# A change to a kernel

A Trainium2 kernel in raw Bass. Each change is traced through the code before it is run; then its result is given, and at the end why.

## The inputs

From the reference program:

~~~python
kernel_name = 'mk_flamingo_gated_d1_seqx_r4_f1eb8e'
~~~

The reference program's inputs, by name, type and shape:

~~~text
x: float32 [4, 1024, 256]
ctx_1024: float32 [4, 77, 256]
mask_Bx1xSxS2_if1: int32 [4, 1, 1024, 77]
g_xattn: float32 [1]
g_ffn: float32 [1]
L0_xattn_w_q: float32 [256, 256]
L0_xattn_b_q: float32 [256]
L0_xattn_w_k: float32 [256, 256]
L0_xattn_b_k: float32 [256]
L0_xattn_w_v: float32 [256, 256]
L0_xattn_b_v: float32 [256]
L0_xattn_w_o: float32 [256, 256]
L0_xattn_b_o: float32 [256]
L0_ffn_gate_w: float32 [4, 256]
L0_ffn_eg: float32 [4, 688, 256]
L0_ffn_eu: float32 [4, 688, 256]
L0_ffn_ed: float32 [4, 256, 688]
L0_ffn_sg: float32 [688, 256]
L0_ffn_su: float32 [688, 256]
L0_ffn_sd: float32 [256, 688]
~~~

## The kernel

This version passes the check below. Parts that the changes do not touch are left out, as marked.

~~~python
import concourse.bass as bass
from concourse import mybir
from contextlib import ExitStack
fp32 = mybir.dt.float32
f32r = mybir.dt.float32r
i32 = mybir.dt.int32
u8 = mybir.dt.uint8
ALU = mybir.AluOpType
ACT = mybir.ActivationFunctionType
AX = mybir.AxisListType
P = 128
B, S, H = 4, 1024, 256
SK = 77
NH, DH = 16, 16
N = B * S
NT = N // P
UT = 2
NU = NT // UT
UB = NU // B
KC = H // P
HH = NH // 2
HW = HH * SK
CH = 5
PW = CH * P
# ... lines 25 to 30 stand in the diff
FH = FF // 2
GU_CUTS = ((0, 512), (512, 1024), (1024, 2 * FF))
GUB = len(GU_CUTS)
FT = FF - (FC - 1) * P
LO_AT = P // 2
NS = (N * TOPK + E * (P - 1)) // P
PASSES = ((0, 0), (0, 1), (1, 0))
XR = 6
NE = N * TOPK // P
EG = 8
# ... lines 41 to 47 left out
def pair_chunk(pair):
    return pair * 2 * SK // P
def value_pieces():
    for m in range(KC):
        for hh in range(HH):
            k = 0
            while k < SK:
                row = hh * SK + k
                n = min(SK - k, P - row % P)
# ... lines 57 to 70 left out
def flamingo(nc, x, ctx_in, mask, g_x, g_f, w_q, b_q, w_k, b_k, w_v, b_v, w_o, b_o,
# ... lines 72 to 79 left out
    AT = [SB0, SB0 + E * GU1 + GAP]
# ... lines 81 to 88 left out
    ident = rest.sb("ident", [P, P])
# ... lines 90 to 94 left out
def load_matrix(eng, v, raw, s_raw, q):
    n, kind = q // 3, "gud"[q % 3]
    src = v["e" + kind][n]
    if kind == "d":
        eng.dma_start(raw[:, 0:KC * FF].rearrange("p (c i) -> p c i", i=FF),
                      src.rearrange("(c p) i -> p c i", p=P)).then_inc(s_raw, 16)
    else:
        full = (FC - 1) * P
        eng.dma_start(raw[:, 0:(FC - 1) * H].rearrange("p (c h) -> p c h", h=H),
                      src[0:full, :].rearrange("(c p) h -> p c h", p=P)).then_inc(s_raw, 16)
        eng.dma_start(raw[0:FF - full, (FC - 1) * H:FC * H], src[full:FF, :]).then_inc(s_raw, 16)
def routed(nc, v, sem, place, banks):
    ident, wgu, wd, expert_of, slots, slot_id = (v[k] for k in (
        "ident", "wgu", "wd", "expert_of", "slots", "slot_id"))
# ... lines 109 to 114 left out
    get_at, add_at = ([sb(f"{n}_at{k}", [P, 1], i32) for k in range(2)] for n in ("get", "add"))
# ... lines 116 to 149 left out
    def on_gpsimd(pool, s_rows_out):
        gather = gathers(pool)
        def add(j, k):
# ... lines 153 to 158 left out
            pool.indirect_dma_start(out, bass.IndirectOffsetOnAxis(add_at[k][:, :], 0),
                                    yout[k][:, :], None, compute_op=ALU.add).then_inc(s_add, 16)
        gather(2, 0)
        for j in range(2):
# ... lines 163 to 166 left out
            add(j, j)
        with pool.Fori(1, (NS - 3) // 2) as h:
            for k in range(2):
                gather(2 * h + k + 3, 1 - k)
                add(2 * h + k, k)
        for j in range((NS - 3) // 2 * 2, NS):
            if j + 3 < NS:
                gather(j + 3, 1 - j % 2)
            add(j, j % 2)
        pool.wait_ge(s_add, 16 * NS)
    def x_high(act):
        def x_hi(j):
            act.wait_ge(s_xT, j + 1)
            wait(act, s_gu, j)
            act.activation(fxT[0][:, :, :], p_x[:, 0:KC * P].rearrange("p (c t) -> p c t", t=P),
                           ACT.Copy).then_inc(s_xhi, 1)
        return x_hi
    def on_scalar(act, down_high):
        x_hi = x_high(act)
        def step(j, k):
# ... lines 187 to 198 left out
            act.activation(hT[0][:, 0:4, :], p_h[0][:, :].rearrange("p (c t) -> p c t", t=P), ACT.Copy)
            act.activation(hT[0][:, 4:FC, :], p_h[1][:, 0:2 * P].rearrange("p (c t) -> p c t", t=P),
                           ACT.Copy).then_inc(s_hhi, 1)
# ... lines 202 to 204 left out
    def x_low(dve):
        def x_lo(j):
            dve.wait_ge(s_xhi, j + 1)
            nc.vector.tensor_tensor(fxT[1][:, :, :], p_x[:, 0:KC * P].rearrange("p (c t) -> p c t", t=P),
                                    fxT[0][:, :, :], ALU.subtract).then_inc(s_xlo, 1)
# ... lines 210 to 212 left out
    def on_vector(dve, down_low):
        x_lo = x_low(dve)
        def result(j, k):
            dve.wait_ge(s_y, j + 1)
            wait(dve, s_add, 16 * (j - 1))
            nc.vector.tensor_scalar(yout[k][:, :], p_y[:, 0:H], slots[:, bass.ds(j, 1)], None,
                                    ALU.mult).then_inc(s_yo, 1)
        def step(j, k):
# ... lines 221 to 223 left out
            nc.vector.tensor_tensor(hid[:, 0:FF], p_gu[:, FF:2 * FF], sil[:, :], ALU.mult).then_inc(s_hid, 1)
            nc.vector.tensor_tensor(hid[:, (FC - 1) * P + LO_AT:(FC - 1) * P + LO_AT + FT],
                                    p_gu[:, 2 * FF - FT:2 * FF], sil[:, FF - FT:FF], ALU.mult).then_inc(s_dup, 1)
# ... lines 227 to 236 left out
            nc.vector.tensor_tensor(hT[1][:, 0:4, :], p_h[0][:, :].rearrange("p (c t) -> p c t", t=P),
                                    hT[0][:, 0:4, :], ALU.subtract)
            nc.vector.tensor_tensor(hT[1][:, 4, :], p_h[1][:, 0:P], hT[0][:, 4, :], ALU.subtract)
            nc.vector.tensor_tensor(hT[0][LO_AT:P, FC - 1, :], p_h[1][LO_AT:P, P:2 * P],
                                    hT[0][LO_AT:P, FC - 1, :], ALU.subtract).then_inc(s_hlo, 1)
# ... lines 242 to 245 left out
    def rows_T(pe):
        def x_T(j, k):
            pe.wait_ge(s_gat[k], 16 * (j // 2 + 1))
            wait(pe, s_xlo, j)
            for c in range(KC):
                last = nc.tensor.transpose(p_x[:, c * P:(c + 1) * P], xin[k][:, c * P:(c + 1) * P], ident[:, :])
            last.then_inc(s_xT, 1)
        return x_T
    def on_tensor(pe):
# ... lines 255 to 276 left out
        def hidden_T(j):
            pe.wait_ge(s_hid, j + 1)
            wait(pe, s_hlo, j)
            for c in range(FC):
                if c == FC - 1:
                    pe.wait_ge(s_dup, j + 1)
                last = nc.tensor.transpose(p_h[c // 4][:, (c % 4) * P:(c % 4 + 1) * P], hid[:, c * P:(c + 1) * P],
                                           ident[:, :])
# ... lines 285 to 314 left out
def attend_share_route(nc, v):
    ident, tgf, xf, out, AT, GU1, WD1, rest = (v[k] for k in ("ident", "tgf", "xf", "out", "AT", "GU1", "WD1", "rest"))
# ... lines 317 to 323 left out
    with st:
# ... lines 325 to 335 left out
        vblk = sb("vblk", [P, 2, KC * HH, 2 * DH])
# ... lines 337 to 345 left out
        kTs = [sb(f"kT_{s}", [P, KC, B * SK], f32r) for s in ("hi", "lo")]
        xnT = sb("xnT", [P, 2, KC, UT * P])
        sb = Home(nc, AT[3], AT[3] + 2 * WD1).sb
        vall = sb("vall", [SK, B, H])
        wq = sb("wq", [P, KC, H])
        wo = sb("wo", [P, KC, H])
        kT = sb("kT", [P, KC, B * SK])
        mask_in = sb("mask_in", [P, 2, UT, SK], i32)
# ... lines 354 to 367 left out
        ctx_sb = pro.sb("ctx_sb", [SK, B, H])
        pro = Home(nc, rest.at, rest.at + 6144)
        hT = [sb("shT_hi", [P, FC, UT * P], f32r)]
        ctxT = pro.sb("ctxT", [P, KC, B * SK])
        wk = pro.sb("wk", [P, KC, H])
# ... lines 373 to 375 left out
        bv = pro.sb("bv", [SK, H])
        gw_sb = pro.sb("gw_sb", [E, H])
# ... lines 378 to 386 left out
        gwT = sb("gwT", [P, KC, CG])
        bk = sb("bk", [P, KC])
# ... lines 389 to 392 left out
        blind = sb("blind", [P, 2, UT, SK], i32)
# ... lines 394 to 434 left out
        p_s = ps("p_s", [P, 4, 512])
        p_t = ps("p_t", [P, 512])
        p_m = ps("p_m", [P, 512])
        p_f = [ps(f"p_f{k}", [P, 512]) for k in range(2)]
        s_ctx, s_wk, s_wv, s_wq, s_wo, s_gw, s_bias, s_tgb, s_init = (sem(n) for n in (
            "s_ctx", "s_wk", "s_wv", "s_wq", "s_wo", "s_gw", "s_bias", "s_tgb", "s_init"))
# ... lines 441 to 447 left out
        (s_id, s_own, s_zero, s_vzero, s_wpad, s_tail, s_const, s_ctxps, s_ctxT, s_gwps, s_gwT, s_kps, s_kT,
         s_khi, s_klo, s_vps, s_vall, s_kbhi, s_kblo, s_kbnext, s_tg, s_tgh, s_bog, s_z) = (sem(n) for n in (
             "s_id s_own s_zero s_vzero s_wpad s_tail s_const s_ctxps s_ctxT s_gwps s_gwT s_kps s_kT "
             "s_khi s_klo s_vps s_vall s_kbhi s_kblo s_kbnext s_tg s_tgh s_bog s_z").split())
# ... lines 452 to 466 left out
        late = routed(nc, v, sem, {"ring": ring, "rows": (rows_at_home, rows_at_home + 16384)},
                      (p_s[:, 0:GUB, :].rearrange("p b n -> p (b n)"), p_m, p_f, p_t))
# ... lines 469 to 480 left out
        def cols(ap, n=UT):
            return ap.rearrange("p (c t) -> p c t", c=n)
        wide_f = [p_f[0], p_s[:, 2, :], p_s[:, 3, :], p_f[1]]
        def bank_at(use, n):
            return wide_f[use % 4] if n >= LATE else p_f[use % 2]
# ... lines 486 to 489 left out
        def e_bank(G):
            if G >= LAST3 + 2 * len(GU):
                return (p_t, p_s[:, 3, :])[(G - LAST3) % 2]
            if G >= LAST3:
                return (p_s[:, 0, :], p_s[:, 1, :], p_t, p_f[0], p_s[:, 2, :])[(G - LAST3) % 5]
            return p_s[:, G % 2, :]
# ... lines 496 to 500 left out
        def w_pieces(w, k, j, c0, cn, bank):
            whole = min(cn, FC - 1 - c0) * P
            if c0 + cn < FC:
                yield w[:, k, j * SGU + c0 * P:j * SGU + c0 * P + whole], bank[:, 0:whole]
            elif j == 0:
                yield w[:, k, c0 * P:FF], bank[:, 0:FF - c0 * P]
            else:
                yield w[:, k, SGU + c0 * P:SGU + c0 * P + whole], bank[:, 0:whole]
                yield w[:, k, LAST_UP:LAST_UP + FT], bank[:, whole:whole + FT]
# ... lines 510 to 521 left out
        def e_part(G, s):
            e, kind, k, c0, cn = e_group(G)
            bank = e_bank(G)
            if kind == "d":
                return (ewd[s][:, e * FC + c0:e * FC + c0 + cn, :],
                        bank[:, 0:cn * H].rearrange("p (c h) -> p c h", h=H))
            o = 0 if kind == "g" else FF
            w = min((c0 + cn) * P, FF) - c0 * P
            return ewgu[s][:, e * KC + k, o + c0 * P:o + c0 * P + w], bank[:, 0:w]
# ... lines 531 to 536 left out
        def _(sp):
            def load_x(n):
                if n >= XR:
                    sp.wait_ge(s_x1st[n % XR], 16 * (n // XR))
                    sp.wait_ge(s_xn, n - XR + 1)
                sp.dma_start(xr[:, n % XR, :, :], x_u[:, n, :, :]).then_inc(s_x[n % XR], 16)
# ... lines 543 to 545 left out
            def place_values(b, part, parts):
                sp.wait_ge(s_vall, 2)
                sp.wait_ge(s_vzero, 1)
                wait(sp, s_PV, UB * (b - 1))
                for m, hh, k0, k1, c, r0 in list(value_pieces())[part::parts]:
# ... lines 551 to 553 left out
                    sp.dma_start(vblk[r0:r0 + k1 - k0, b % 2, at, hh % 2 * DH:(hh % 2 + 1) * DH],
                                 vall[k0:k1, b, h * DH:(h + 1) * DH],
# ... lines 556 to 569 left out
            def load_x1(n):
                sp.wait_ge(s_x1st[n % XR], 16 * (n // XR + 1))
                wait(sp, s_y, n - 1)
                sp.dma_start(x1in[:, n % 2, :, :].rearrange("p t h -> p (t h)"), x1_d[n]).then_inc(s_x1in[n % 2], 16)
            def store_y(n):
                sp.wait_ge(s_y, n + 1)
                sp.dma_start(o_u[:, n, :, :], yout[:, n % 2, :, :]).then_inc(s_out[n % 2], 16)
            def expert_matrix(q):
                if q < 2:
                    sp.wait_ge(s_wtr, PER)
# ... lines 580 to 588 stand in the diff
            load_x(1)
            sp.dma_start(gw_sb[:, :], v["gate_w"]).then_inc(s_gw, 16)
            load_mask(1)
            full = (FC - 1) * P
            for k, kind in enumerate("gu"):
                src = v["s" + kind]
                sp.dma_start(raw[k][:, 0:(FC - 1) * H].rearrange("p (c h) -> p c h", h=H),
                             src[0:full, :].rearrange("(c p) h -> p c h", p=P)).then_inc(s_sraw[kind], 16)
                sp.dma_start(raw[k][0:FT, (FC - 1) * H:FC * H], src[full:FF, :]).then_inc(s_sraw[kind], 16)
            sp.dma_start(wo[:, :, :], v["w_o"].rearrange("(c p) d -> p c d", p=P)).then_inc(s_wo, 16)
            for n in range(2, 4):
                load_x(n)
# ... lines 601 to 604 left out
            def step(i):
                if i >= 1 and has(i + 3):
                    load_x(i + 3)
# ... lines 608 to 634 left out
                if i > 0 and (i - 1) // UB + 1 < B:
# ... lines 636 to 656 left out
        def _(pool):
            def rstd(n, k, s_mv, s_ve, s_pw, s_rs, s_used):
# ... lines 659 to 661 left out
                pool.tensor_tensor(rs[k][:, par, :], mv[k][:, par, :, 1], epst[:, :], ALU.add).then_inc(s_ve, 1)
                pool.tensor_tensor(nb[k][:, par, :], mv[k][:, par, :, 0], minus[:, :], ALU.mult).then_inc(s_ve, 1)
# ... lines 664 to 666 left out
                pool.tensor_tensor(nb[k][:, par, :], nb[k][:, par, :], rs[k][:, par, :], ALU.mult).then_inc(s_rs, 1)
# ... lines 668 to 671 left out
            def residual_bias(n):
# ... lines 673 to 676 left out
                pool.tensor_tensor(u, u, bog[:, :].unsqueeze(1).broadcast_to([P, UT, H]), ALU.add).then_inc(s_xb, 1)
            def normalise(n, j):
                t, m = j % 2, j // 2
                pool.wait_ge(s_rec, 4 * n + j + 1)
                pr_ = prob[n % 2][t][:, m * PW:m * PW + HW].rearrange("p (h k) -> p h k", k=SK)
                pool.tensor_tensor(pr_, pr_, rinv[:, t, m * HH:(m + 1) * HH].unsqueeze(2).broadcast_to([P, HH, SK]),
                                   ALU.mult).then_inc(s_P, 1)
            def key_block(b, s, m, done):
                return pool.tensor_tensor(
                    kblk[s][:, b % 2, m * HW:(m + 1) * HW].rearrange("p (h k) -> p h k", h=HH),
                    kTs[s][:, m, b * SK:(b + 1) * SK].unsqueeze(1).broadcast_to([P, HH, SK]),
                    own[:, :].unsqueeze(2).broadcast_to([P, HH, SK]), ALU.mult).then_inc(done, 1)
            def xn_lo(n):
# ... lines 690 to 692 left out
                pool.tensor_tensor(xns[1][:, n % 2, :, :], xin[:, n % 2, :, :], xns[0][:, n % 2, :, :],
                                   ALU.subtract).then_inc(s_xnlo, 1)
            def h_lo(n, c):
                pool.wait_ge(s_hhi, FC * n + c + 1)
                wait(pool, s_D, n)
                pool.tensor_tensor(hT[1][:, c, :], hid[:, c, :], hT[0][:, c, :], ALU.subtract).then_inc(s_hlo, 1)
            pool.memset(ident[:, :], 0.0).then_inc(s_id, 1)
            pool.memset(own[:, :], 1.0).then_inc(s_own, 1)
            pool.memset(half[:, :], -0.5).then_inc(s_const, 1)
            pool.memset(epst[:, :], EPS).then_inc(s_const, 1)
            pool.memset(minus[:, :], -1.0).then_inc(s_const, 1)
            pool.wait_ge(s_id, 1)
            pool.affine_select(out=ident[:, :], in_=ident[:, :], compare_op=ALU.not_equal, fill=1.0,
                               base=0, pattern=[[-1, P]], channel_multiplier=1).then_inc(s_id, 1)
            pool.wait_ge(s_own, 1)
            pool.affine_select(out=own[:, :], in_=own[:, :], compare_op=ALU.is_ge, fill=0.0,
                               base=0, pattern=[[-DH, HH]], channel_multiplier=1).then_inc(s_own, 1)
            pool.wait_ge(s_own, 2)
# ... lines 711 to 718 stand in the diff
                key_block(0, 1, m, s_kblo)
            rstd1(1)
            for s in range(2):
                pool.memset(swgu[s][:, :, FF:LAST_UP].bitcast(fp32), 0.0).then_inc(s_wpad, 1)
            pool.memset(gwT[:, :, :], 0.0).then_inc(s_gwT, 1)
            pool.memset(tail[:, :, :], 0.0).then_inc(s_wpad, 1)
            pool.memset(hT[0][:, FC - 1, :].bitcast(fp32), 0.0).then_inc(s_wpad, 1)
            residual_bias(0)
            pool.memset(zeros[:, :], 0.0).then_inc(s_z, 1)
            def down_tail():
                pool.wait_ge(s_wpad, 4)
                pool.wait_ge(s_sraw["d"], 16)
                src = raw[0][:, 0:KC * FF].rearrange("p (c i) -> p c i", i=FF)[:, :, FF - FT:FF]
                pool.tensor_copy(tail[:, :, 0:FT], src).then_inc(s_tail, 1)
                pool.tensor_copy(tail[:, :, LO_AT:LO_AT + FT], src).then_inc(s_tail, 1)
            def tails(e):
                q = 3 * e + 2
                pool.wait_ge(s_raw[q % 2], raw_count(q))
                if e == 0:
                    pool.wait_ge(s_wtr, PER)
                else:
                    pool.wait_ge(s_etr, PER * e)
                src = raw[q % 2][:, 0:KC * FF].rearrange("p (c i) -> p c i", i=FF)[:, :, FF - FT:FF]
                pool.tensor_copy(tail[:, :, 0:FT], src).then_inc(s_tail, 1)
                pool.tensor_copy(tail[:, :, LO_AT:LO_AT + FT], src).then_inc(s_tail, 1)
# ... lines 744 to 749 stand in the diff
                pool.wait_ge(s_xn, NU)
                for k in range(XR):
                    pool.wait_ge(s_x1st[k], 16 * len(range(k, NU, XR)))
                pool.memset(below[:, :], 1.0).then_inc(s_pool, 1)
                pool.memset(ones[:, :], 1.0).then_inc(s_consts, 1)
                for k in range(2):
                    pool.memset(fresh[k][:, :], 1.0).then_inc(s_pool, 1)
                pool.wait_ge(s_pool, 3)
                for k, n in enumerate((E, NT)):
                    pool.memset(fresh[k][:, :].rearrange("p (a b) -> p a b", b=n)[:, :, 0], 0.0).then_inc(s_consts, 1)
# ... lines 760 to 853 left out
            def row_ids(g):
# ... lines 855 to 859 left out
                pool.tensor_tensor(at_val[g % 2][:, :, 0, :], at_til[g % 2][:, :, :],
                                   id_cols[:, columns(g)].unsqueeze(2).broadcast_to(shape), ALU.mult).then_inc(s_vid, 1)
            def low_shares(g):
                shape = [P, EG, NSP]
                pool.tensor_tensor(at_val[g % 2][:, :, 2, :], at_til[g % 2][:, :, :],
                                   w_parts[1][:, columns(g)].unsqueeze(2).broadcast_to(shape),
                                   ALU.mult).then_inc(s_vlo, 1)
# ... lines 867 to 952 left out
        def _(act):
# ... lines 954 to 961 left out
            def xT_copy(n):
                act.wait_ge(s_xT, n + 1)
                wait(act, s_q, n)
                act.activation(xT[:, :, :], cols(p_m[:, :]), ACT.Copy).then_inc(s_xTc, 1)
# ... lines 966 to 972 left out
            def exps(n, j, h0=0, h1=HH):
# ... lines 974 to 978 left out
                for h in range(h0, h1):
                    hd = m * HH + h
                    col = (h % 4) * SK
                    last = act.activation(prob[n % 2][t][:, m * PW + h * SK:m * PW + (h + 1) * SK],
                                          p_s[:, 2 * t + h // 4, col:col + SK], ACT.Exp,
# ... lines 984 to 986 left out
            def t_copy(n, g):
                act.wait_ge(s_T, 5 * n + g + 1)
                wait(act, s_PV, n)
                act.activation(pT[:, 2 * g:2 * g + 2, :], cols(p_t[:, :]), ACT.Copy).then_inc(s_Tc, 1)
            def xn_copy(n):
# ... lines 992 to 994 left out
                act.activation(xnT[:, n % 2, :, :], cols(p_m[:, :]), ACT.Copy).then_inc(s_xnc, 1)
            def lg_copy(n):
                act.wait_ge(s_lg, n + 1)
                act.activation(lgT[:, n, :], p_t[:, 0:UT * P // 4], ACT.Copy).then_inc(s_lgc, 1)
            def xn_hi(n):
                act.wait_ge(s_xin[n % 2], 16 * (n // 2 + 1))
                wait(act, s_F, FC * (n - 1))
                act.activation(xns[0][:, n % 2, :, :], xin[:, n % 2, :, :], ACT.Copy).then_inc(s_xnhi, 1)
# ... lines 1003 to 1008 left out
            def h_hi(n, c):
# ... lines 1010 to 1014 left out
                act.activation(hT[0][0:r, c, :], hid[0:r, c, :], ACT.Copy).then_inc(s_hhi, 1)
            def w_hi(w):
                kind, k, c0, cn = w_group(w)
                act.wait_ge(s_wtr, w + 1)
                bank = p_f[w % 2]
                if kind == "d":
                    last = act.activation(swd[0][:, c0:c0 + cn, :], bank[:, :].rearrange("p (c h) -> p c h", h=H),
                                          ACT.Copy)
                else:
                    for dst, src in w_pieces(swgu[0], k, "gu".index(kind), c0, cn, bank):
                        last = act.activation(dst, src, ACT.Copy)
                last.then_inc(s_whi, 1)
            def e_hi(G):
# ... lines 1028 to 1038 left out
                    act.wait_ge(s_F, FC * NU)
                if G == LAST3 + 2 * len(GU):
                    act.wait_ge(s_D, NU)
                dst, src = e_part(G, 0)
                act.activation(dst, src, ACT.Copy).then_inc(s_ehi, 1)
            act.dma_start(bk[:, :], v["b_k"].rearrange("(c p) -> p c", p=P), allow_slow_non_contiguous=True).then_inc(s_bias, 16)
            act.dma_start(bq[:, :], v["b_q"].rearrange("(c p) -> p c", p=P), allow_slow_non_contiguous=True).then_inc(s_bias, 16)
            act.dma_start(bv[:, :], v["b_v"].partition_broadcast(SK)).then_inc(s_bias, 16)
            act.dma_start(tgx[:, :], v["g_x"].partition_broadcast(P), allow_slow_non_contiguous=True).then_inc(s_tgb, 16)
            act.dma_start(tgf[:, :], v["g_f"].partition_broadcast(P), allow_slow_non_contiguous=True).then_inc(s_tgb, 16)
# ... lines 1049 to 1064 stand in the diff
                exps(0, 1)
                xT_copy(1)
                w_hi(0)
                exps(0, 2)
                q_hi(1)
                exps(0, 3, 0, HH // 2)
                w_hi(1)
                w_hi(2)
                normed(2)
                exps(0, 3, HH // 2)
# ... lines 1075 to 1213 left out
            def shares_at(g):
# ... lines 1215 to 1219 left out
                for c in range(EG):
                    col = g * EG + c
                    last = act.activation(at_val[g % 2][:, c, 1, :], at_til[g % 2][:, c, :], ACT.Copy,
# ... lines 1223 to 1389 left out
        def _(dve):
            def settle():
                dve.sem_inc(s_turn, 1)
            def stats(n, src, k, s_bst, s_mv):
                for t in range(UT):
                    last = nc.vector.bn_stats(bst[k][:, t, :], src[:, t, :])
# ... lines 1396 to 1401 left out
            def stats_1(n):
                dve.wait_ge(s_x[n % XR], 16 * (n // XR + 1))
                wait(dve, s_rs1, n - 1)
                settle()
                stats(n, xr[:, n % XR, :, :], 0, s_bst1, s_mv1)
            def attended(n):
# ... lines 1408 to 1410 left out
                nc.vector.scalar_tensor_tensor(out=slot, in0=cols(p_m[:, :]), scalar=tgx[:, :], in1=slot,
                                               op0=ALU.mult, op1=ALU.add).then_inc(s_x1, 1)
            def attention_out(n):
                dve.wait_ge(s_PV, n + 1)
                wait(dve, s_Wo, n)
                nc.vector.tensor_copy(oT[:, :, :], cols(p_m[:, :])).then_inc(s_oT, 1)
            def last_t_copy(n):
# ... lines 1418 to 1420 left out
                nc.vector.tensor_copy(pT[:, 8:10, :], cols(p_t[:, :])).then_inc(s_Tc, 1)
            def normed_2(n):
# ... lines 1423 to 1426 left out
                for t in range(UT):
                    last = nc.vector.scalar_tensor_tensor(
                        out=xn[:, par, t, :], in0=xr[:, n % XR, t, :], scalar=rs[1][:, par, t:t + 1],
                        in1=nb[1][:, par, t:t + 1].broadcast_to([P, H]), op0=ALU.mult, op1=ALU.add)
# ... lines 1431 to 1437 left out
            def q_lo(n):
                dve.wait_ge(s_qhi, n + 1)
                for m in range(KC):
                    last = nc.vector.scalar_tensor_tensor(
                        out=qT[1][:, n % 2, m, :], in0=p_m[:, m * UT * P:(m + 1) * UT * P], scalar=bq[:, m:m + 1],
                        in1=qT[0][:, n % 2, m, :], op0=ALU.add, op1=ALU.subtract)
# ... lines 1444 to 1448 left out
            def half_max(n, j):
# ... lines 1450 to 1454 left out
                sc = p_s[:, 2 * t:2 * t + 2, 0:4 * SK].rearrange("p n (h k) -> p n h k", k=SK)
                shape = [P, 2, 4, SK]
# ... lines 1457 to 1467 left out
            def inner(n, c):
                bank = f_bank(n, c)
                if c < FC - 1:
                    r, up = P, bank[:, UT * P:2 * UT * P]
                else:
                    r, up = FT, bank[LO_AT:LO_AT + FT, 0:UT * P]
                dve.wait_ge(s_th, FC * n + c + 1)
                half_gate = th[0:r, (FC * n + c) % 4, :]
                nc.vector.scalar_tensor_tensor(out=half_gate, in0=half_gate, scalar=1.0, in1=bank[0:r, 0:UT * P],
                                               op0=ALU.add, op1=ALU.mult).then_inc(s_ah, 1)
# ... lines 1478 to 1480 left out
                nc.vector.tensor_tensor(hid[0:r, c, :], up, half_gate, ALU.mult).then_inc(s_hid, 1)
            def last_lo(n):
                dve.wait_ge(s_hhi, FC * (n + 1))
                nc.vector.tensor_tensor(hT[0][LO_AT:LO_AT + FT, FC - 1, :], hid[0:FT, FC - 1, :],
                                        hT[0][0:FT, FC - 1, :], ALU.subtract).then_inc(s_hlast, 1)
            def result(n):
# ... lines 1487 to 1491 left out
                nc.vector.scalar_tensor_tensor(out=yout[:, n % 2, :, :], in0=cols(d_bank(n)[:, :]),
                                               scalar=tgfh[:, :], in1=x1in[:, n % 2, :, :], op0=ALU.mult,
                                               op1=ALU.add).then_inc(s_y, 1)
            def w_lo(w):
                kind, k, c0, cn = w_group(w)
                dve.wait_ge(s_whi, w + 1)
                bank = p_f[w % 2]
                if kind == "d":
                    last = nc.vector.tensor_tensor(swd[1][:, c0:c0 + cn, :], bank[:, :].rearrange("p (c h) -> p c h", h=H),
                                                   swd[0][:, c0:c0 + cn, :], ALU.subtract)
                else:
                    j = "gu".index(kind)
                    for (dst, src), (hi, _) in zip(w_pieces(swgu[1], k, j, c0, cn, bank),
                                                   w_pieces(swgu[0], k, j, c0, cn, bank)):
                        last = nc.vector.tensor_tensor(dst, src, hi, ALU.subtract)
                last.then_inc(s_wlo, 1)
            def e_lo(G):
                dve.wait_ge(s_ehi, G + 1)
                dst, src = e_part(G, 1)
                nc.vector.tensor_tensor(dst, src, e_part(G, 0)[0], ALU.subtract).then_inc(s_elo, 1)
            def key_hi(m):
                nc.vector.tensor_tensor(
                    kblk[0][:, 0, m * HW:(m + 1) * HW].rearrange("p (h k) -> p h k", h=HH),
                    kTs[0][:, m, 0:SK].unsqueeze(1).broadcast_to([P, HH, SK]),
                    own[:, :].unsqueeze(2).broadcast_to([P, HH, SK]), ALU.mult).then_inc(s_kbhi, 1)
            nc.vector.memset(hidden[:, :], -10000.0).then_inc(s_zero, 1)
            for k in range(2):
                for t in range(UT):
# ... lines 1520 to 1542 stand in the diff
                nc.vector.tensor_tensor(vall[:, 2 * k:2 * k + 2, :], cols(p_f[k][0:SK, :]),
                                        bv[:, :].unsqueeze(1).broadcast_to([SK, 2, H]), ALU.add).then_inc(s_vall, 1)
            dve.wait_ge(s_tg, 2)
            nc.vector.tensor_scalar(bog[:, :], bog[:, :], tgx[:, :], None, ALU.mult).then_inc(s_bog, 1)
            nc.vector.tensor_scalar(tgfh[:, :], tgf[:, :], 0.5, None, ALU.mult).then_inc(s_tgh, 1)
            dve.wait_ge(s_tgh, 1)
# ... lines 1549 to 1554 stand in the diff
                half_max(0, 2)
                stats_1(2)
                w_lo(0)
                no_sight(1)
                half_max(0, 3)
                recip(0, 1)
                q_lo(1)
                recip(0, 2)
                w_lo(1)
                w_lo(2)
                half_max(1, 0)
                w_lo(3)
                stats_1(3)
# ... lines 1568 to 1588 left out
                stats_1(4)
# ... lines 1590 to 1603 left out
                stats_1(5)
# ... lines 1605 to 1616 left out
            def even_step(i):
# ... lines 1618 to 1624 left out
                if has(i + 2):
                    stats_1(i + 2)
# ... lines 1627 to 1653 left out
            def odd_step(i):
# ... lines 1655 to 1664 left out
                if has(i + 2):
                    stats_1(i + 2)
# ... lines 1667 to 1700 left out
            def first_of(dst, values, top):
                dve.wait_ge(s_consts, 4)
                link(tt(eq[:, :, :], values, top[:, :].unsqueeze(2).broadcast_to(wide), ALU.is_equal))
                link(nc.vector.tensor_tensor_scan(seen[:, :, :].rearrange("p t e -> p (t e)"), fresh[0][:, :],
                                                  eq[:, :, :].rearrange("p t e -> p (t e)"), 0.0, ALU.mult, ALU.add))
                link(nc.vector.scalar_tensor_tensor(out=dst[:, :, :], in0=seen[:, :, :], scalar=1.0, in1=eq[:, :, :],
                                                    op0=ALU.is_equal, op1=ALU.mult))
            def below_top():
# ... lines 1709 to 1712 left out
                lg = p_s[:, 0:2, :].rearrange("p b (t s) -> p (b t) s", s=CG)[:, :, 0:E]
                link(nc.vector.tensor_reduce(top1[:, :], lg, AX.X, ALU.max))
                tt(ex[:, :, :], lg, top1[:, :].unsqueeze(2).broadcast_to(wide), ALU.subtract).then_inc(s_p, 1)
            def probabilities():
                dve.wait_ge(s_ex, 1)
                link(nc.vector.tensor_reduce(den[:, :], pr[:, :, :], AX.X, ALU.add))
                link(nc.vector.reciprocal(den[:, :], den[:, :]))
                link(tt(pr[:, :, :], pr[:, :, :], den[:, :].unsqueeze(2).broadcast_to(wide), ALU.mult))
                link(nc.vector.tensor_reduce(top1[:, :], pr[:, :, :], AX.X, ALU.max))
            def without_first():
                link(nc.vector.scalar_tensor_tensor(out=left[:, :, :], in0=pick[0][:, :, :], scalar=-2.0,
                                                    in1=pr[:, :, :], op0=ALU.mult, op1=ALU.add))
                link(nc.vector.tensor_reduce(top2[:, :], left[:, :, :], AX.X, ALU.max))
            def chosen():
                link(tt(sel[:, :, :].rearrange("p e t -> p t e"), pick[0][:, :, :], pick[1][:, :, :], ALU.add))
            def ranks():
                link(nc.vector.tensor_tensor_scan(cum[:, :, :].rearrange("p e t -> p (e t)"), fresh[1][:, :],
                                                  sel[:, :, :].rearrange("p e t -> p (e t)"), 0.0, ALU.mult, ALU.add))
                nc.vector.tensor_copy(total[:, :], cum[:, :, NT - 1]).then_inc(s_tot, 1)
            def shares():
                link(nc.vector.scalar_tensor_tensor(out=den[:, :], in0=top1[:, :], scalar=1e-20, in1=top2[:, :],
                                                    op0=ALU.add, op1=ALU.add))
                link(nc.vector.reciprocal(den[:, :], den[:, :]))
            def weights():
                for k, top in enumerate((top1, top2)):
                    link(nc.vector.scalar_tensor_tensor(out=weight[:, k, :], in0=top[:, :], scalar=tgf[:, :],
                                                        in1=den[:, :], op0=ALU.mult, op1=ALU.mult))
                w_cols = weight[:, :, :].rearrange("p k t -> p (k t)")
                link(nc.vector.tensor_copy(w_parts[0][:, :], w_cols))
                link(tt(w_parts[1][:, :], w_cols, w_parts[0][:, :], ALU.subtract))
                dve.sem_inc(s_weights, 1)
            def counts():
                dve.wait_ge(s_base, 1)
                link(nc.vector.tensor_copy(base[:, :], p_t[:, 0:E]))
                link(ts(count[:, :], p_t[:, E:2 * E], float(P - 1), None, ALU.add))
# ... lines 1748 to 1751 left out
            def starts():
                nc.vector.memset(start[:, 0:1], 0.0).then_inc(s_zero, 1)
                dve.wait_ge(s_zero, 10)
                for e in range(1, E):
                    link(tt(start[:, e:e + 1], start[:, e - 1:e], padded[:, e - 1:e], ALU.add))
                link(nc.vector.scalar_tensor_tensor(out=base[:, :], in0=base[:, :], scalar=-1.0, in1=start[:, :],
                                                    op0=ALU.add, op1=ALU.add))
            def numbered():
                link(tt(cum[:, :, :], cum[:, :, :], base[:, :].unsqueeze(2).broadcast_to([P, E, NT]), ALU.add))
            def position(k):
                link(tt(ttmp[:, :, :], pick[k][:, :, :], cum[:, :, :].rearrange("p e t -> p t e"), ALU.mult))
                link(nc.vector.tensor_reduce(posf[:, k * NT:(k + 1) * NT], ttmp[:, :, :], AX.X, ALU.add))
# ... lines 1764 to 1769 left out
            def experts_of_tiles():
# ... lines 1771 to 1773 left out
                for e in range(2, E):
                    link(ts(hit[:, :], tile_at[:, :], start[0:1, e:e + 1], None, ALU.is_ge))
                    link(tt(te[:, :], te[:, :], hit[:, :], ALU.add))
# ... lines 1777 to 1792 left out
            def table():
                dve.wait_ge(s_spread, PIECES)
                ts(spare[:, :], p_m[:, 0:NS], 0.0, row_at[:, :], ALU.is_equal, ALU.mult).then_inc(s_table, 1)
                nc.vector.tensor_copy(slots[:, :], p_m[:, NSP:NSP + NS]).then_inc(s_table, 1)
                dve.wait_ge(s_table, 2)
                nc.vector.scalar_tensor_tensor(out=slot_id[:, :], in0=p_m[:, 0:NS], scalar=float(N), in1=spare[:, :],
                                               op0=ALU.add, op1=ALU.add).then_inc(s_table, 1)
                tt(slots[:, :], p_m[:, 2 * NSP:2 * NSP + NS], slots[:, :], ALU.add).then_inc(s_table, 1)
# ... lines 1801 to 1948 left out
        def _(pe):
            def x_T(n):
# ... lines 1951 to 1953 left out
                for k in range(KC):
                    for t in range(UT):
                        last = nc.tensor.transpose(p_m[:, (k * UT + t) * P:(k * UT + t + 1) * P],
                                                   xh[:, t, k * P:(k + 1) * P], ident[:, :])
# ... lines 1958 to 1965 left out
            def scores(n, j):
                t, m = j % 2, j // 2
                b = n // UB
                wait(pe, s_exp, 4 * n + j - 1)
                if j == 0:
                    pe.wait_ge(s_qlo, n + 1)
                if b == 0:
                    pe.wait_ge(s_kbhi, m + 1)
                    pe.wait_ge(s_kblo, m + 1)
                else:
                    pe.wait_ge(s_kbnext, 4 * b)
                for q, (x, w) in enumerate(PASSES):
                    for k in range(2):
                        c0 = m * HW + k * 4 * SK
                        rows = slice(k * P // 2, (k + 1) * P // 2)
                        last = nc.tensor.matmul(p_s[:, 2 * t + k, 0:4 * SK], qT[x][rows, n % 2, m, t * P:(t + 1) * P],
                                                kblk[w][rows, b % 2, c0:c0 + 4 * SK], start=(q == 0), stop=(q == 2))
                last.then_inc(s_S, 1)
            def prob_T(n, g):
                pe.wait_ge(s_P, 4 * n + (2 if g < 2 else 4))
                wait(pe, s_Tc, 5 * n + g)
                if n == 0 and g == 0:
                    pe.wait_ge(s_gwT, 2)
                if g == 0:
                    wait(pe, s_lgc, n - 1)
                for k in range(2):
                    for t in range(UT):
                        c = 2 * g + k
                        last = nc.tensor.transpose(p_t[:, (k * UT + t) * P:(k * UT + t + 1) * P],
                                                   prob[n % 2][t][:, c * P:(c + 1) * P], ident[:, :])
                last.then_inc(s_T, 1)
            def prob_v(n):
# ... lines 1998 to 2002 left out
                for m in range(KC):
                    for k in range(2):
                        for pair in range(HH // 2):
                            d0 = pair * 2 * DH
                            last = nc.tensor.matmul(p_m[d0:d0 + 2 * DH, m * UT * P:(m + 1) * UT * P],
                                                    vblk[:, b % 2, (m * (HH // 2) + pair) * 2 + k, :],
# ... lines 2009 to 2020 left out
            def xn_T(n):
# ... lines 2022 to 2024 left out
                for k in range(KC):
                    for t in range(UT):
                        last = nc.tensor.transpose(p_m[:, (k * UT + t) * P:(k * UT + t + 1) * P],
                                                   xn[:, n % 2, t, k * P:(k + 1) * P], ident[:, :])
                last.then_inc(s_xnT, 1)
            def logits(n):
# ... lines 2031 to 2033 left out
                for k in range(KC):
                    rows = xnT[:, n % 2, k, :].rearrange("p (t j) -> p j t", j=4)
                    for j in range(4):
                        last = nc.tensor.matmul(p_t[CG * j:CG * (j + 1), 0:UT * P // 4], gwT[:, k, :], rows[:, j, :],
                                                start=(k == 0), stop=(k == KC - 1), tile_position=(0, CG * j))
                last.then_inc(s_lg, 1)
            def logits_T():
                pe.wait_ge(s_lgc, NU)
                pe.wait_ge(s_exp, 4 * NU)
                for pair in range(NU // 2):
                    last = nc.tensor.transpose(p_s[:, pair // 4, pair % 4 * P:(pair % 4 + 1) * P],
                                               lgT[:, 2 * pair:2 * pair + 2, :].rearrange("p u t -> p (u t)"), ident[:, :])
                last.then_inc(s_lgT, 1)
            def gate_up(n, c, part=None):
# ... lines 2048 to 2050 left out
                bank = f_bank(n, c)
                for j in halves if part is None else (part,):
                    for k in range(KC):
                        for q, (w, x) in enumerate(PASSES):
                            last = nc.tensor.matmul(bank[:, j * UT * P:(j + 1) * UT * P],
# ... lines 2056 to 2082 left out
            def down(n, part=None):
# ... lines 2084 to 2092 left out
                bank = d_bank(n)
                for t in range(UT) if part is None else (part,):
                    at = slice(t * P, (t + 1) * P)
                    for c in range(FC - 1):
                        for q, (x, w) in enumerate(PASSES):
                            nc.tensor.matmul(bank[:, t * H:(t + 1) * H], hT[x][:, c, at], swd[w][:, c, :],
                                             start=(c == 0 and q == 0), stop=False)
                    for w in range(2):
                        last = nc.tensor.matmul(bank[:, t * H:(t + 1) * H], hT[0][:, FC - 1, at], swd[w][:, FC - 1, :],
# ... lines 2102 to 2104 left out
            def w_T(w):
# ... lines 2106 to 2110 left out
                bank = p_f[w % 2]
                src_raw = raw["gud".index(kind) % 2]
                pe.wait_ge(s_sraw[kind], 16 if kind == "d" else 32)
                if kind == "d":
                    if c0 + cn == FC:
                        pe.wait_ge(s_tail, 2)
                    for c in range(c0, c0 + cn):
                        for kk in range(KC):
                            src = tail[:, kk, :] if c == FC - 1 else src_raw[:, kk * FF + c * P:kk * FF + (c + 1) * P]
                            last = nc.tensor.transpose(bank[:, (c - c0) * H + kk * P:(c - c0) * H + (kk + 1) * P],
                                                       src, ident[:, :])
                else:
                    for c in range(c0, c0 + cn):
                        r = P if c < FC - 1 else FT
                        last = nc.tensor.transpose(bank[:, (c - c0) * P:(c - c0) * P + r],
                                                   src_raw[0:r, c * H + k * P:c * H + (k + 1) * P], ident[0:r, 0:r])
                last.then_inc(s_wtr, 1)
            def e_T(G):
# ... lines 2129 to 2144 left out
                bank = e_bank(G)
                pe.wait_ge(s_raw[q % 2], raw_count(q))
                for c in range(c0, c0 + cn):
                    r = min(P, FF - c * P)
                    if kind == "d":
                        if c == FC - 1:
                            pe.wait_ge(s_tail, 2 * e + 4)
                        for kk in range(KC):
                            src = tail[:, kk, :] if c == FC - 1 else raw[q % 2][:, kk * FF + c * P:kk * FF + (c + 1) * P]
                            last = nc.tensor.transpose(bank[:, (c - c0) * H + kk * P:(c - c0) * H + (kk + 1) * P],
                                                       src, ident[:, :])
                    else:
                        last = nc.tensor.transpose(bank[:, (c - c0) * P:(c - c0) * P + r],
                                                   raw[q % 2][0:r, c * H + k * P:c * H + (k + 1) * P], ident[0:r, 0:r])
                last.then_inc(s_etr, 1)
# ... lines 2160 to 2182 stand in the diff
                    pe.wait_ge(s_wv, 16)
                for b in range(2 * half, 2 * half + 2):
                    for k in range(KC):
                        last = nc.tensor.matmul(p_f[half][0:SK, b % 2 * H:(b % 2 + 1) * H],
                                                ctxT[:, k, b * SK:(b + 1) * SK], wv[:, k, :],
# ... lines 2188 to 2197 stand in the diff
                w_T(1)
                scores(0, 3)
                q_T(1)
                w_T(2)
                scores(1, 0)
                prob_T(0, 0)
                w_T(3)
                w_T(4)
                x_T(2)
                prob_T(0, 1)
                scores(1, 1)
# ... lines 2209 to 2211 left out
                scores(1, 2)
                prob_T(0, 3)
                prob_T(0, 4)
                scores(1, 3)
                prob_v(0)
                scores(2, 0)
# ... lines 2218 to 2220 left out
                scores(2, 1)
# ... lines 2222 to 2225 left out
                scores(2, 2)
# ... lines 2227 to 2230 left out
                scores(2, 3)
# ... lines 2232 to 2234 left out
                scores(3, 0)
                prob_T(2, 0)
                out_proj(1)
                scores(3, 1)
# ... lines 2239 to 2241 left out
                scores(3, 2)
# ... lines 2243 to 2248 left out
                scores(3, 3)
                logits(1)
                prob_v(2)
            def even_step(i):
                n = (i - FIRST) // 2
                if has(i):
                    scores(i, 0)
# ... lines 2256 to 2261 left out
                if has(i):
                    scores(i, 1)
# ... lines 2264 to 2270 left out
                if has(i):
                    scores(i, 2)
# ... lines 2273 to 2280 left out
                if has(i):
                    scores(i, 3)
# ... lines 2283 to 2290 left out
            def odd_step(i):
                n = (i - FIRST) // 2
                if has(i):
                    scores(i, 0)
                    scores(i, 1)
# ... lines 2296 to 2311 left out
                if has(i):
                    scores(i, 2)
                    scores(i, 3)
# ... lines 2315 to 2330 left out
            def bases():
# ... lines 2332 to 2334 left out
                nc.tensor.matmul(p_t[:, 0:E], below[:, :], total[:, :], start=True, stop=True)
                nc.tensor.matmul(p_t[:, E:2 * E], ones[:, :], total[:, :], start=True, stop=True).then_inc(s_base, 1)
# ... lines 2337 to 2478 left out
def kernel(**inputs):
# ... lines 2480 to 2492 left out
    return r.results[0]["out_rows"][0:N].reshape(B, S, H)
~~~

## The check

Each version is built for the chip and then run in the instruction-level simulator with its race detector on. The run must end, and the outputs must be finite and agree with the reference within bounds. A version can fail by a data race, a semaphore race, a deadlock, NaN or inf, wrong values, a read of memory that it has not written, or a refusal by the build. The simulator fills memory that was never written with NaN and refuses most reads of bytes that still belong to an earlier tile.

## Change 1, to the kernel above

~~~diff
--- before.py
+++ after.py
@@ -25,6 +25,7 @@
 E = 4
 EPS = 1e-5
 CG = 32
+GW_AT = 480
 TOPK = 2
 FF = 688
 FC = -(-FF // P)
@@ -580,9 +581,9 @@
                 else:
                     sp.wait_ge(s_etr, groups_before(q - 1))
                 load_matrix(sp, v, raw[q % 2], s_raw[q % 2], q)
+            load_x(0)
             sp.dma_start(ctx_sb[:, :, :], v["ctx_in"].rearrange("b k d -> k b d")).then_inc(s_ctx, 16)
             sp.dma_start(wk[:, :, :], v["w_k"].rearrange("(c p) d -> p c d", p=P)).then_inc(s_wk, 16)
-            load_x(0)
             sp.dma_start(wq[:, :, :], v["w_q"].rearrange("(c p) d -> p c d", p=P)).then_inc(s_wq, 16)
             load_mask(0)
             sp.dma_start(wv[:, :, :], v["w_v"].rearrange("(c p) d -> p c d", p=P)).then_inc(s_wv, 16)
@@ -711,8 +712,8 @@
             pool.affine_select(out=own[:, :], in_=own[:, :], compare_op=ALU.is_ge, fill=0.0,
                                base=DH - 1, pattern=[[DH, HH]], channel_multiplier=-1).then_inc(s_own, 1)
             pool.wait_ge(s_const, 3)
+            pool.memset(vblk[:, :, :, :], 0.0).then_inc(s_vzero, 1)
             rstd1(0)
-            pool.memset(vblk[:, :, :, :], 0.0).then_inc(s_vzero, 1)
             pool.wait_ge(s_own, 3)
             pool.wait_ge(s_klo, 1)
             for m in range(KC):
@@ -744,6 +745,9 @@
             def next_keys(i, m):
                 b = i // UB + 1
                 if i % UB in (1, 2) and b < B:
+                    if b == 1:
+                        pool.wait_ge(s_khi, 2)
+                        pool.wait_ge(s_klo, 2)
                     wait(pool, s_S, 4 * UB * (b - 1))
                     key_block(b, i % UB - 1, m, s_kbnext)
             def route_consts():
@@ -1049,16 +1053,15 @@
             act.dma_start(bog[:, :], v["b_o"].partition_broadcast(P)).then_inc(s_tgb, 16)
             normed(0)
             act.wait_ge(s_kT, 2)
-            act.activation(kTs[0][:, :, :], kT[:, :, :], ACT.Copy).then_inc(s_khi, 1)
+            act.activation(kTs[0][:, :, 0:SK], kT[:, :, 0:SK], ACT.Copy).then_inc(s_khi, 1)
             xT_copy(0)
             act.wait_ge(s_bias, 48)
             q_hi(0)
             act.wait_ge(s_tgb, 48)
             act.activation(tgx[:, :], tgx[:, :], ACT.Tanh).then_inc(s_tg, 1)
             act.activation(tgf[:, :], tgf[:, :], ACT.Tanh).then_inc(s_tg, 1)
-            act.wait_ge(s_gwps, 1)
-            act.wait_ge(s_gwT, 1)
-            act.activation(gwT[:, :, 0:E], p_t[:, 0:KC * E].rearrange("p (c e) -> p c e", e=E), ACT.Copy).then_inc(s_gwT, 1)
+            act.wait_ge(s_kT, 4)
+            act.activation(kTs[0][:, :, SK:B * SK], kT[:, :, SK:B * SK], ACT.Copy).then_inc(s_khi, 1)
             normed(1)
             def first_steps():
                 exps(0, 0)
@@ -1520,23 +1523,35 @@
                     for m in range(KC):
                         nc.vector.memset(prob[k][t][:, m * PW + HW:(m + 1) * PW], 0.0).then_inc(s_zero, 1)
             dve.wait_ge(s_zero, 9)
+            def keys_T(src, b0, b1):
+                for m in range(KC):
+                    nc.vector.tensor_scalar(kT[:, m, b0 * SK:b1 * SK], src[:, m * (b1 - b0) * SK:(m + 1) * (b1 - b0) * SK],
+                                            bk[:, m:m + 1], DH ** -0.5, ALU.add, ALU.mult).then_inc(s_kT, 1)
+            def keys_lo(b0, b1, n):
+                dve.wait_ge(s_khi, n + 1)
+                dve.wait_ge(s_kT, KC * (n + 1))
+                nc.vector.tensor_tensor(kTs[1][:, :, b0 * SK:b1 * SK], kT[:, :, b0 * SK:b1 * SK],
+                                        kTs[0][:, :, b0 * SK:b1 * SK], ALU.subtract).then_inc(s_klo, 1)
+            stats_1(0)
+            dve.wait_ge(s_ctxps, 1)
+            nc.vector.tensor_copy(ctxT[:, :, 0:SK], cols(p_s[:, 0, 0:KC * SK])).then_inc(s_ctxT, 1)
+            dve.wait_ge(s_bias, 48)
+            dve.wait_ge(s_kps, 1)
+            keys_T(p_s[:, 1, :], 0, 1)
+            dve.wait_ge(s_ctxps, 2)
             for k in range(KC):
-                dve.wait_ge(s_ctxps, k + 1)
-                nc.vector.tensor_copy(ctxT[:, k, :], p_s[:, k, 0:B * SK]).then_inc(s_ctxT, 1)
-            stats_1(0)
-            dve.wait_ge(s_bias, 48)
-            for m in range(KC):
-                dve.wait_ge(s_kps, m + 1)
-                nc.vector.tensor_scalar(kT[:, m, :], p_s[:, 2 + m, 0:B * SK], bk[:, m:m + 1], DH ** -0.5,
-                                        ALU.add, ALU.mult).then_inc(s_kT, 1)
-            dve.wait_ge(s_khi, 1)
-            dve.wait_ge(s_kT, 2)
-            nc.vector.tensor_tensor(kTs[1][:, :, :], kT[:, :, :], kTs[0][:, :, :], ALU.subtract).then_inc(s_klo, 1)
+                nc.vector.tensor_copy(ctxT[:, k, SK:B * SK], p_f[k][:, 0:(B - 1) * SK]).then_inc(s_ctxT, 1)
+            keys_lo(0, 1, 0)
             dve.wait_ge(s_own, 3)
             for m in range(KC):
                 key_hi(m)
             q_lo(0)
             no_sight(0)
+            dve.wait_ge(s_kps, 2)
+            keys_T(p_t, 1, B)
+            dve.wait_ge(s_gwps, 1)
+            dve.wait_ge(s_gwT, 1)
+            nc.vector.tensor_copy(gwT[:, :, 0:E], p_t[:, GW_AT:GW_AT + KC * E].rearrange("p (c e) -> p c e", e=E)).then_inc(s_gwT, 1)
             stats_1(1)
             def context_values(k):
                 dve.wait_ge(s_vps, k + 1)
@@ -1549,6 +1564,7 @@
             def first_steps():
                 half_max(0, 0)
                 half_max(0, 1)
+                keys_lo(1, B, 1)
                 context_values(0)
                 recip(0, 0)
                 context_values(1)
@@ -2160,23 +2176,32 @@
             pe.wait_ge(s_id, 2)
             pe.wait_ge(s_ctx, 16)
             for k in range(KC):
-                for b in range(B):
-                    last = nc.tensor.transpose(p_s[:, k, b * SK:(b + 1) * SK], ctx_sb[:, b, k * P:(k + 1) * P],
+                last = nc.tensor.transpose(p_s[:, 0, k * SK:(k + 1) * SK], ctx_sb[:, 0, k * P:(k + 1) * P], ident[0:SK, 0:SK])
+            last.then_inc(s_ctxps, 1)
+            def keys_of(b0, b1, bank):
+                for m in range(KC):
+                    for k in range(KC):
+                        last = nc.tensor.matmul(bank[:, m * (b1 - b0) * SK:(m + 1) * (b1 - b0) * SK],
+                                                wk[:, k, m * P:(m + 1) * P], ctxT[:, k, b0 * SK:b1 * SK],
+                                                start=(k == 0), stop=(k == KC - 1))
+                last.then_inc(s_kps, 1)
+            pe.wait_ge(s_ctxT, 1)
+            pe.wait_ge(s_wk, 16)
+            keys_of(0, 1, p_s[:, 1, :])
+            for k in range(KC):
+                for b in range(1, B):
+                    last = nc.tensor.transpose(p_f[k][:, (b - 1) * SK:b * SK], ctx_sb[:, b, k * P:(k + 1) * P],
                                                ident[0:SK, 0:SK])
-                last.then_inc(s_ctxps, 1)
-            pe.wait_ge(s_ctxT, KC)
-            pe.wait_ge(s_wk, 16)
-            for m in range(KC):
-                for k in range(KC):
-                    last = nc.tensor.matmul(p_s[:, 2 + m, 0:B * SK], wk[:, k, m * P:(m + 1) * P], ctxT[:, k, :],
-                                            start=(k == 0), stop=(k == KC - 1))
-                last.then_inc(s_kps, 1)
+            last.then_inc(s_ctxps, 1)
             x_T(0)
             pe.wait_ge(s_wq, 16)
             q_T(0)
+            pe.wait_ge(s_ctxT, 1 + KC)
+            keys_of(1, B, p_t)
             pe.wait_ge(s_gw, 16)
             for k in range(KC):
-                last = nc.tensor.transpose(p_t[:, k * E:(k + 1) * E], gw_sb[:, k * P:(k + 1) * P], ident[0:E, 0:E])
+                last = nc.tensor.transpose(p_t[:, GW_AT + k * E:GW_AT + (k + 1) * E], gw_sb[:, k * P:(k + 1) * P],
+                                           ident[0:E, 0:E])
             last.then_inc(s_gwps, 1)
             def values_of_context(half):
                 if half == 0:
@@ -2188,10 +2213,10 @@
                                                 start=(k == 0), stop=(k == KC - 1))
                 last.then_inc(s_vps, 1)
             def first_steps():
+                scores(0, 0)
+                scores(0, 1)
                 values_of_context(0)
-                scores(0, 0)
                 values_of_context(1)
-                scores(0, 1)
                 x_T(1)
                 scores(0, 2)
                 w_T(0)
~~~

### Trace

1. The diff, in order.
- Constant `GW_AT = 480` is added.
- SP: `load_x(0)` moves ahead of the `ctx_sb` and `wk` loads.
- Pool: the `vblk` memset (`s_vzero`) moves ahead of `rstd1(0)`.
- Pool `next_keys`: waits on `s_khi` 2 and `s_klo` 2 are added for b == 1.
- ACT: the `kTs[0]` copy splits into columns 0:77 (`s_kT` 2) and 77:308 (`s_kT` 4). The `gwT` copy and its waits `s_gwps` 1 and `s_gwT` 1 leave ACT.
- DVE prologue: `keys_T` and `keys_lo` are split by batch. `stats_1(0)` moves first. Key columns are read from p_s bank 1 and `p_t`. The `gwT` copy, with its two waits, now stands before `stats_1(1)`.
- DVE `first_steps`: `keys_lo(1, B, 1)` is added.
- PE prologue: batch 0 is transposed into p_s bank 0 with its keys in bank 1. Batches 1 to 3 are transposed into `p_f[k]` with their keys in `p_t`. The gate transposes go to `p_t` columns 480 to 487.
- PE `first_steps`: `scores(0, 0)` and `scores(0, 1)` come before both `values_of_context`.

2. Widths. `keys_of(0, 1, ...)` writes columns 0:154 of bank 1. `keys_of(1, B, p_t)` has width 3*77 = 231 per m, so it writes 0:231 and 231:462. The gate weights take 480:484 and 484:488, clear of 462 and below 512. The transposes into `p_f[k]` cover 0:231. All outputs are fp32 and stay in one bank. For each m the k = 0, 1 pair finishes before the next `start`, so a cleared `has_written` bit hits no open group.

3. Moved SP load and Pool memset. `load_x(0)` has n < XR and takes no wait, so its move only changes issue order. The `vblk` memset has no printed input. `place_values` waits on `s_vzero` 1, and the memset now comes earlier, so nothing is lost there.

4. Counts. `keys_T(.., 0, 1)` brings `s_kT` to 2 and `keys_T(p_t, 1, B)` brings it to 4. ACT waits for 2, then 4. `keys_lo(0, 1, 0)` waits for `s_khi` 1 and `s_kT` 2; `keys_lo(1, B, 1)` waits for 2 and 4. `s_ctxT` goes to 1, then 2 and 3; PE waits for 1, then `1 + KC` = 3. `s_ctxps` and `s_kps` each reach 2. No wait asks for more than is produced.

5. Does ACT deadlock on `s_kT` 4? DVE reaches `keys_T(p_t, 1, B)` after `q_lo(0)`, which needs `s_qhi` from `q_hi(0)`. On ACT, `q_hi(0)` stands ahead of the wait for 4. PE reaches `keys_of(1, B, p_t)` after `q_T(0)`, needing `s_ctxT` 3, which DVE gives before `keys_lo(0, 1, 0)`. That chain advances.

6. Bank reuse. Can `scores(0, 0)` overwrite p_s banks 0 and 1 while DVE reads them? It waits `s_kbhi` 1, incremented by `key_hi(0)`. That follows `keys_lo(0, 1, 0)`, whose wait `s_kT` 2 covers the bank 1 reads; PE itself waited `s_ctxT` 1 for the bank 0 read. `values_of_context` writes `p_f[half]` after PE's wait for `s_ctxT` 3, so the copies out of `p_f` are complete.

7. Can the gate transposes meet DVE in `p_t`? PE increments `s_kps` to 2, waits `pe.wait_ge(s_gw, 16)` and writes 480:488 on all 128 partitions. DVE after `dve.wait_ge(s_kps, 2)` reads 0:462 of the same bank on all partitions. `dve.wait_ge(s_gwps, 1)` comes only after `keys_T(p_t, 1, B)`. No wait orders the pair. The bytes are disjoint, but the Trainium skill's PSUM page says a TensorE write and a VectorE read in one bank and quadrant at once collide even at disjoint columns. This is a real hazard. In time it is likely missed, because DVE still has two `key_hi`, `q_lo(0)` and `no_sight(0)` to do while PE needs only `s_gw`. Whether a detector reports it depends on whether it works by bank or by bytes.

8. The moved `gwT` copy. DVE now runs, in this order:
`dve.wait_ge(s_gwT, 1)`, the copy into `gwT`, then `stats_1(1)`.
Who gives `s_gwT` its first increment? Only Pool: `pool.memset(gwT[:, :, :], 0.0).then_inc(s_gwT, 1)`. What precedes it on Pool? The `key_block(0, 1, m, s_kblo)` calls, then `rstd1(1)`, then two `swgu` memsets, then this memset. The diff moves nothing between these.

9. What does `rstd1(1)` need? Its body includes `pool.tensor_tensor(rs[k][:, par, :], mv[k][:, par, :, 1], epst[:, :], ALU.add)`, which reads the variance of unit 1. That is written by DVE in `stats(n, xr[:, n % XR, :, :], 0, s_bst1, s_mv1)`, called from `stats_1(1)`. The wait lines of `rstd` (659 to 661) are left out, but `s_mv` is a parameter, and a correct kernel needs a wait for it before that read. So `rstd1(1)` cannot finish before `stats_1(1)` has run.

10. The cycle. DVE stands at `s_gwT` 1 with `stats_1(1)` behind it. Pool stands in `rstd1(1)` waiting for unit 1 statistics, with the `gwT` memset behind it. Before the change the `s_gwT` wait was on ACT, and DVE went straight from `no_sight(0)` to `stats_1(1)`, which released Pool. Could another `stats_1(1)` or an earlier `s_gwT` increment open it? The only other increment is the copy itself, behind the same wait. Printed DVE calls before that point are `stats_1(0)` only. Both queues are in order, so the cycle holds on every schedule.

11. Consequences. ACT stops in `normed(1)`, which needs the unit 1 result; PE gets `scores(0, 0)` but stops at `x_T(1)`, which needs what `normed(1)` writes. The run cannot end.

12. Remaining places. The `next_keys` waits for `s_khi` 2 and `s_klo` 2 match the two increments. `key_block(0, 1, m, ...)` reads only columns 0:77, covered by `s_klo` 1.

13. Weighing. The `p_t` overlap of step 7 is unordered but at disjoint columns and probably apart in time. The `s_gwT` against `stats_1(1)` cycle is certain. The forecast is a hang between DVE and Pool in the prologue, with a bank conflict report as the lesser alternative.

Verdict before the run: it deadlocks (chance of passing: 3 in 100).

### Result

The version failed with a data race.

~~~text
PsumBankConflict: PSUM bank conflict (core 0): DVE READ(p_t) and the earlier PE WRITE(p_t) both use PSUM bank 4, partitions 0-31, and nothing orders them: the earlier instruction is PE instruction #26 and engine DVE is only synchronized with PE instructions through #24.
Prior Instruction I-5930 :  PE Matmult out=[dt.float32@p_t_set+484:[[512, 128], [1, 4]]] in=[dt.float32@ident_53_set:[[128, 4], [1, 4]], dt.float32@gw_sb_101_set+128:[[256, 4], [1, 128]]] start_tensor_calc=True stop_tensor_calc=True is_transpose=True tile_size=(32, 128) tile_position=(0, 0)  update:S[s_gwps]++1
Current Instruction I-3740 : DVE TensorScalarPtr wait:S[s_kps]>=2 out=[dt.float32@kT_82_set+77:[[616, 128], [1, 231]]] in=[dt.float32@p_t_set:[[512, 128], [1, 231]], dt.float32@bk_112_set:[[2, 128], [1, 1]], 0.25] op0=AluOpType.add reverse0=False op1=AluOpType.mult reverse1=False apply_transpose=False is_tensor_scalar_addr=False is_scalar_tensor_tensor=False is_tensor_tensor_scan=False negate_second_output=False  update:S[s_kT]++1
~~~

## Trying a fix

Step 7 found it: PE #26 is the second gate transpose, writing column 484 of `p_t`, while DVE's `s_kps` 2 covers PE only through #24. PE must wait for `s_kT` 4. The cycle of steps 8 to 10 also stands, so `stats_1(1)` moves ahead of the `gwT` copy.

~~~diff
--- before.py
+++ after.py
@@ -1550,8 +1550,8 @@
             dve.wait_ge(s_kps, 2)
             keys_T(p_t, 1, B)
+            stats_1(1)
             dve.wait_ge(s_gwps, 1)
             dve.wait_ge(s_gwT, 1)
             nc.vector.tensor_copy(gwT[:, :, 0:E], p_t[:, GW_AT:GW_AT + KC * E].rearrange("p (c e) -> p c e", e=E)).then_inc(s_gwT, 1)
-            stats_1(1)
             def context_values(k):
                 dve.wait_ge(s_vps, k + 1)
@@ -2199,4 +2199,5 @@
             pe.wait_ge(s_ctxT, 1 + KC)
             keys_of(1, B, p_t)
+            pe.wait_ge(s_kT, 2 * KC)
             pe.wait_ge(s_gw, 16)
             for k in range(KC):
~~~

Both DVE reads of the keys in `p_t` finish before `s_kT` 4 lets PE write the gate columns. PE has already issued `q_T(0)` and `keys_of(1, B, p_t)`, so the new wait closes no cycle. `stats_1(1)` now frees Pool to clear `gwT`. The remaining risk is a left-out buffer overlap that relied on `s_klo` 1 or `stats_1(0)` coming after all context work. Chance of passing: 80 in 100.

The patched version passed the check.

The run confirms that the patched version passes; it was not run on a chip. The `s_kT` wait cures the conflict and gives up the gate transposes' overlap with DVE's key reads; `s_gwps` 1 ahead of `keys_T(p_t, 1, B)` would also order them. "The cycle of steps 8 to 10 also stands" rests on `rstd`'s left-out wait, likely for unit 1 statistics, and no run tested the `stats_1(1)` hunk alone.

## Why change 1 failed

The deciding rule comes from the Trainium skill's PSUM page: a TensorE write and a VectorE read in one bank and quadrant at once raise `PSUM_COLLISION` even at disjoint columns, and the reader mostly gets wrong data. Before the change the keys stood in p_s banks 2 and 3, and `p_t` held only gate weights, read after `s_gwps` 1. A chip is exposed whenever the two accesses overlap; whether they do is not run.

The trace in hindsight. Step 7 found the exact pair, then set it aside with "In time it is likely missed". Step 13 ranked it below the cycle as "probably apart in time". The check needs a semaphore order, not luck in timing. Disjoint columns were already known not to help.

Program order also decides the ranking. `keys_T(p_t, 1, B)` stands before `dve.wait_ge(s_gwT, 1)` on the DVE queue, so the unordered read is issued before DVE can reach the wait that would hang it. Nothing in the cycle holds PE back from its gate transposes.

The cycle of steps 8 to 10 is likely real, but no run showed it. Its last link, the wait inside `rstd1(1)`, is inferred, so "certain" in step 13 was too strong. The patched version does not have it: `stats_1(1)` now stands ahead of DVE's wait for `s_gwT` 1.

To carry over. When a change lets two different engines among PE, ACT and DVE use one PSUM bank, check that their accesses to the same 32-partition quadrant of it are ordered, reads and disjoint columns included, and do not discount a missing wait by estimated timing. When an unordered pair and a hang are found, rank the pair first if its access stands ahead of the hanging wait on the shared engine's queue and nothing in the hang holds the other engine's access back.
